# Pre-normalised graph layer: capped neighbour maximum, projection and residual

A Trainium2 kernel in raw Bass, and a series of changes to it. Each change is traced through the code, then its result is given.

The kernel walks eight batches as four pairs, with one half of many buffers for each parity. The Scalar engine turns adjacency tiles into masks, computes the layer-norm sums and copies results out of PSUM, while Pool finishes the normalisation, shares with it the splitting of `h` into three bf16 parts and adds the skip input. The Tensor engine transposes masks, ranks each neighbour within its group, gathers one neighbour level at a time through one-hot matmuls and projects the result. The Vector engine caps rows at 25 neighbours, builds the one-hots and folds each gathered level into `agg` by a maximum. The engines are ordered against each other by counting semaphores, and `level` counts folded and gathered levels across all batches.

## The reference

~~~python
import numpy as np
import jax
import jax.numpy as jnp
def _softmax(x, axis=-1):
    return jax.nn.softmax(x, axis=axis)
def _gelu(x):
    return jax.nn.gelu(x, approximate=True)
def _silu(x):
    return jax.nn.silu(x)
def _sigmoid(x):
    return jax.nn.sigmoid(x)
def _layernorm(x, axis=-1, eps=1e-05):
    m = jnp.mean(x, axis=axis, keepdims=True)
    v = jnp.var(x, axis=axis, keepdims=True)
    return (x - m) / jnp.sqrt(v + eps)
def _scatter_add(tgt, idx, src, axis=0):
    return tgt.at[idx].add(src)
def _segment_sum(src, seg, n):
    return jax.ops.segment_sum(src, seg, n)
kernel_name = 'mk_adj_preln_d1_adj_r2_2fc3c0'
def setup_inputs(seed: int=0):
    np.random.seed(seed)
    _w = jnp.asarray
    def _rec_inputs():
        import jax
        import jax.numpy as jnp
        _gk = jax.random.key(seed)
        x = -0.0005146 + 1 * jax.random.normal(jax.random.fold_in(_gk, 1), (8, 1024, 128), jnp.float32)
        _w = (1.0 + jnp.arange(1024, dtype=jnp.float32)) ** (-0.5)
        _w = _w / _w.mean()
        _pij = jnp.clip(0.0078125 * _w[:, None] * _w[None, :], 0.0, 1.0)
        _a = jax.random.uniform(jax.random.fold_in(_gk, 2), (8, 1024, 1024)) < _pij
        adj = _a.astype(jnp.int32)
        return (x, adj)
    x, adj = _rec_inputs()
    def _L0_gnn_setup():
        import jax, jax.numpy as jnp
        import numpy as np
        B, N, C, OUT, S = (4, 1024, 128, 128, 25)
        DENSITY = 0.008
        key = jax.random.key(seed)
        kA, kX, kW = jax.random.split(key, 3)
        A = jax.random.bernoulli(kA, DENSITY, (B, N, N)).astype(jnp.int32)
        X = jax.random.normal(kX, (B, N, C), dtype=jnp.float32)
        W = jax.random.normal(kW, (2 * C, OUT), dtype=jnp.float32) * np.float32(1.0 / np.sqrt(2 * C))
        b = jnp.zeros((OUT,), dtype=jnp.float32)
        return {'A': A, 'X': X, 'W': W, 'b': b}
    _L0_gnn_all = _L0_gnn_setup()
    _L0_gnn_in = {k: v for k, v in _L0_gnn_all.items() if k in ('W', 'b')}
    del _L0_gnn_all
    return {'x': x, 'adj': adj, 'L0_gnn_W': _L0_gnn_in['W'], 'L0_gnn_b': _L0_gnn_in['b']}
def reference(x, adj, L0_gnn_W, L0_gnn_b):
    import jax
    import jax.numpy as jnp
    def _L0_gnn_ref(A, X, W, b):
        import jax, jax.numpy as jnp
        import numpy as np
        B, N, C, OUT, S = (4, 1024, 128, 128, 25)
        DENSITY = 0.008
        mask = A != 0
        neg_inf = jnp.float32(-jnp.inf)
        pri = -jnp.arange(N, dtype=jnp.float32)
        scores = jnp.where(mask, pri, neg_inf)
        vals, idx = jax.lax.top_k(scores, S)
        valid = vals > neg_inf
        feats = jax.vmap(lambda x, i: x[i])(X, idx)
        feats = jnp.where(valid[..., None], feats, neg_inf)
        agg = feats.max(axis=2)
        degree = mask.sum(axis=-1)
        agg = jnp.where((degree <= S)[..., None], jnp.maximum(agg, 0.0), agg)
        h = jnp.concatenate([X, agg], axis=-1)
        out = jax.nn.relu(jnp.einsum('bnf,fo->bno', h, W) + b)
        return out
    h = jnp.maximum(_layernorm(x, axis=-1), 0.0)
    x = x + _L0_gnn_ref(adj, h, L0_gnn_W, L0_gnn_b)
    return x
_drawn_inputs = setup_inputs
def setup_inputs(seed=0):
    import zlib
    import numpy as np
    out = dict(_drawn_inputs(seed))
    spreads = {'L0_gnn_b': (0.0, 0.1)}
    factors = {}
    for name, (base, spread) in spreads.items():
        noise = np.random.default_rng([zlib.crc32(name.encode()), seed]).standard_normal(out[name].shape)
        drawn = base * np.exp(spread * noise) if base else spread * noise
        out[name] = jnp.asarray(drawn.astype(out[name].dtype))
    for name, factor in factors.items():
        out[name] = (out[name] * factor).astype(out[name].dtype)
    return out
~~~

## The kernel

This version passes the check below.

~~~python
from contextlib import ExitStack, nullcontext
import concourse.bass as bass
from concourse import mybir
F32 = mybir.dt.float32
BF16 = mybir.dt.bfloat16
I32 = mybir.dt.int32
ALU = mybir.AluOpType
ACT = mybir.ActivationFunctionType
AX = mybir.AxisListType
def gnn_layer(nc, x, adj, w, bias, out):
    P = 128
    NBATCH, N, C = x.shape
    OUT = w.shape[1]
    Q = N // P
    TILES = N // P
    SAMPLES = 25
    EPS = 1e-5
    PARTS = 3
    MARK = 128.0
    MIN_LEVELS = 3
    KVALS = 32
    SLOTS = 4
    PAIRS = NBATCH // 2
    LAST = PAIRS - 1
    N_CONSTS = 11
    x_v = x.rearrange("b (p q) c -> b p (q c)", q=Q)
    out_v = out.rearrange("b (p q) c -> b p (q c)", q=Q)
    adj_v = adj.rearrange("b (t p) j -> b t p j", p=P)
    ctx = ExitStack()
    with ctx:
        def sb(name, shape, dt):
            return ctx.enter_context(nc.sbuf_tensor(name, shape, dt))
        def ps(name, shape, dt):
            return ctx.enter_context(nc.psum_tensor(name, shape, dt))
        def sem(name):
            return ctx.enter_context(nc.semaphore(name))
        ident_b = sb("ident_b", [P, P], BF16)
        ident_f = sb("ident_f", [P, P], F32)
        rank_w = sb("rank_w", [P, P], BF16)
        ones_row = sb("ones_row", [P, N], BF16)
        level_val = sb("level_val", [P, KVALS], F32)
        half = sb("half", [P, Q], F32)
        w_sb = sb("w_sb", [P, 2, OUT], F32)
        bias_row = sb("bias_row", [1, OUT], F32)
        ones_f = sb("ones_f", [1, P], F32)
        adj_in = sb("adj_in", [P, SLOTS, N], I32)
        sign = sb("sign", [P, 2, N], BF16)
        mask = sb("mask", [P, 2, TILES, N], BF16)
        degree = sb("degree", [P, 2, TILES], F32)
        degree_all = sb("degree_all", [P, 2, TILES], F32)
        degree_int = sb("degree_int", [P, 2, TILES], I32)
        prefix = sb("prefix", [P, N], BF16)
        mask_t = sb("mask_t", [P, 2, Q, P], BF16)
        rank = sb("rank", [P, 2, TILES, Q * P], BF16)
        count_max = sb("count_max", [P, 2, TILES], F32)
        count_all = sb("count_all", [P, 2, TILES], F32)
        levels_int = sb("levels_int", [P, 2, TILES], I32)
        x_in = sb("x_in", [P, 2, Q, C], F32)
        x_skip = sb("x_skip", [P, 2, Q, C], F32)
        trash = sb("trash", [P, Q, C], BF16)
        neg_mean = sb("neg_mean", [P, Q], F32)
        sq_sum = sb("sq_sum", [P, Q], F32)
        var_eps = sb("var_eps", [P, Q], F32)
        rstd = sb("rstd", [P, Q], F32)
        h_norm = sb("h_norm", [P, Q, C], F32)
        h = sb("h", [P, 2, Q, C], F32)
        h_parts = sb("h_parts", [P, 2, PARTS, Q, C], BF16)
        h_rest = sb("h_rest", [P, Q, C], F32)
        h_t = sb("h_t", [P, 2, Q, P], F32)
        onehot = sb("onehot", [P, 2, Q, P], BF16)
        level_top = sb("level_top", [P, 2, P], F32)
        agg = sb("agg", [P, 2, N], F32)
        relu = sb("relu", [P, Q, OUT], F32)
        y = sb("y", [P, 2, Q, OUT], F32)
        gathered = ps("gathered", [P, 2, Q, P], F32)
        mask_tp = ps("mask_tp", [P, Q, P], BF16)
        rank_ps = ps("rank_ps", [P, Q, P], F32)
        misc = ps("misc", [P, 512], F32)
        counts = misc[:, 0:TILES * Q].rearrange("p (t q) -> p t q", q=Q)
        def projection():
            return misc[:, P:P + OUT]
        s_passed = {e: sem("passed_" + e) for e in ("SP", "Activation", "Pool", "DVE", "PE")}
        s_consts = sem("consts")
        s_weights = sem("weights")
        s_x = [sem(f"x_loaded{k}") for k in range(2)]
        s_skip = [sem(f"x_skip_loaded{k}") for k in range(2)]
        s_adj = [sem(f"adj_loaded{k}") for k in range(SLOTS)]
        s_stored = [sem(f"stored{k}") for k in range(2)]
        s_signed = sem("signed")
        s_masked = sem("masked")
        s_deg_all = sem("degree_all_done")
        s_deg_int = sem("degree_int_done")
        s_capped = sem("capped")
        s_transposed = sem("mask_transposed")
        s_mask_t = sem("mask_t_copied")
        s_ranked = sem("ranked")
        s_counted = sem("counted")
        s_rank_sb = sem("rank_copied")
        s_cmax = sem("count_max_done")
        s_call = sem("count_all_done")
        s_levels = sem("levels_known")
        s_mean = sem("neg_mean_done")
        s_sq = sem("sq_sum_done")
        s_var = sem("var_done")
        s_rstd = sem("rstd_done")
        s_norm = sem("h_norm_done")
        s_h = sem("h_done")
        s_hi = sem("h_hi_done")
        s_rest = sem("h_rest_done")
        s_mid = sem("h_mid_done")
        s_lo = sem("h_lo_done")
        s_h_tp = sem("h_transposed")
        s_h_t = sem("h_t_copied")
        s_onehot = sem("onehot_ready")
        s_gathered = sem("level_gathered")
        s_top = sem("level_top_done")
        s_agg = sem("agg_ready")
        s_proj = sem("projected")
        s_relu = sem("relu_done")
        s_y = sem("y_ready")
        block = ctx.enter_context(nc.Block())
        def number(pair, par):
            return 2 * pair + par
        def following(pair, par):
            return (pair, 1) if par == 0 else (pair + 1, 0)
        def previous(pair, par):
            return (pair, 0) if par == 1 else (pair - 1, 1)
        def where(eng, cond):
            return nullcontext() if cond is True else eng.If(cond)
        def earlier(n):
            return n if type(n) is int else n & 0xFFFF
        def wait_alone(eng, semaphore, value):
            eng.wait_ge(semaphore, value)
            if type(value) is not int:
                eng.sem_inc(s_passed[eng.engine.name], 1)
        def has_next(pair, par):
            return True if par == 0 else pair < LAST
        def has_second_next(pair, par):
            return pair < LAST
        def has_previous(pair, par):
            return True if par == 1 else pair > 0
        @block.sync
        def _(sp):
            def existing(b):
                return b if type(b) is int else nc.s_assert_within(
                    b, 0, NBATCH - 1, skip_runtime_bounds_check_because="the loop's branches bound it")
            def load_x(pair, par):
                sp.dma_start(x_in[:, par, :, :].rearrange("p q c -> p (q c)"),
                             x_v[existing(number(pair, par))]).then_inc(s_x[par], 16)
            def load_tile(b, t):
                sp.dma_start(adj_in[:, t % SLOTS, :], adj_v[existing(b), t]).then_inc(s_adj[t % SLOTS], 16)
            for t in range(SLOTS):
                load_tile(0, t)
            load_x(0, 0)
            sp.dma_start(w_sb[:, :, :], w.rearrange("(g p) o -> p g o", p=P)).then_inc(s_weights, 16)
            sp.dma_start(bias_row[:, :], bias.rearrange("(a o) -> a o", a=1)).then_inc(s_weights, 16)
            load_x(0, 1)
            for u in range(SLOTS, 2 * TILES):
                sp.wait_ge(s_signed, u - SLOTS + 1)
                load_tile(u // TILES, u % TILES)
            with sp.Fori(0, PAIRS) as pair:
                for par in range(2):
                    b = number(pair, par)
                    with where(sp, pair > 0):
                        wait_alone(sp, s_y, earlier(b - 1))
                    sp.dma_start(x_skip[:, par, :, :].rearrange("p q c -> p (q c)"),
                                 x_v[b]).then_inc(s_skip[par], 16)
                    with where(sp, has_second_next(pair, par)):
                        wait_alone(sp, s_norm, b + 1)
                        load_x(pair + 1, par)
                        for t in range(TILES):
                            wait_alone(sp, s_signed, TILES * (b + 2) + t - SLOTS + 1)
                            load_tile(b + 2, t)
                    with where(sp, has_previous(pair, par)):
                        sp.wait_ge(s_y, earlier(b))
                        sp.dma_start(out_v[existing(b - 1)], y[:, 1 - par, :, :].rearrange("p q c -> p (q c)")
                                     ).then_inc(s_stored[1 - par], 16)
            sp.wait_ge(s_y, NBATCH)
            sp.dma_start(out_v[NBATCH - 1], y[:, 1, :, :].rearrange("p q c -> p (q c)")).then_inc(s_stored[1], 16)
            for par in range(2):
                sp.wait_ge(s_stored[par], 16 * PAIRS)
        @block.scalar
        def _(act):
            def mask_tile(pair, par, t):
                act.wait_ge(s_adj[t % SLOTS], 16 * (TILES // SLOTS * number(pair, par) + t // SLOTS + 1))
                nc.scalar.activation(sign[:, t % 2, :], adj_in[:, t % SLOTS, :], ACT.Sign).then_inc(s_signed, 1)
                act.wait_ge(s_signed, TILES * number(pair, par) + t + 1)
                nc.scalar.activation(mask[:, par, t, :], sign[:, t % 2, :], ACT.Square,
                                     accum_out=degree[:, par, t:t + 1]).then_inc(s_masked, 1)
            def mask_t_copy(b, t, first=False):
                u = TILES * b + t
                if not first:
                    act.wait_ge(s_counted, u - 1)
                act.wait_ge(s_transposed, u + 1)
                nc.scalar.activation(mask_t[:, t % 2, :, :], mask_tp[:, :, :], ACT.Copy).then_inc(s_mask_t, 1)
            def rank_copy(b, par, t):
                act.wait_ge(s_ranked, TILES * b + t + 1)
                nc.scalar.activation(rank[:, par, t, :], rank_ps[:, :, :].rearrange("p q n -> p (q n)"),
                                     ACT.Copy).then_inc(s_rank_sb, 1)
            def norm_stats(pair, par):
                act.wait_ge(s_x[par], 16 * (pair + 1))
                for q in range(Q):
                    last = nc.scalar.activation(trash[:, q, :], x_in[:, par, q, :], ACT.Copy, scale=-1.0 / C,
                                                accum_out=neg_mean[:, q:q + 1])
                last.then_inc(s_mean, 1)
                act.wait_ge(s_mean, number(pair, par) + 1)
                for q in range(Q):
                    last = nc.scalar.activation(trash[:, q, :], x_in[:, par, q, :], ACT.Square,
                                                bias=neg_mean[:, q:q + 1], accum_out=sq_sum[:, q:q + 1])
                last.then_inc(s_sq, 1)
            def h_and_hi(b, par):
                act.wait_ge(s_norm, b + 1)
                nc.scalar.activation(h[:, par, :, :], h_norm[:, :, :], ACT.Relu).then_inc(s_h, 1)
                act.wait_ge(s_h, b + 1)
                nc.scalar.activation(h_parts[:, par, 0, :, :], h[:, par, :, :], ACT.Copy).then_inc(s_hi, 1)
            def h_mid(b, par):
                act.wait_ge(s_rest, b + 1)
                nc.scalar.activation(h_parts[:, par, 1, :, :], h_rest[:, :, :], ACT.Copy).then_inc(s_mid, 1)
            def relu_copy(b, s):
                act.wait_ge(s_proj, earlier(TILES * b + s + 1))
                nc.scalar.activation(relu[:, s, :], projection(), ACT.Relu).then_inc(s_relu, 1)
            for t in range(TILES):
                mask_tile(0, 0, t)
            norm_stats(0, 0)
            for t in range(TILES):
                mask_t_copy(0, t, first=t < 2)
                if t >= 1:
                    rank_copy(0, 0, t - 1)
                if t == 2:
                    h_and_hi(0, 0)
                if t == 5:
                    h_mid(0, 0)
            rank_copy(0, 0, TILES - 1)
            for t in range(TILES):
                mask_tile(0, 1, t)
            with act.Fori(0, PAIRS) as pair:
                for par in range(2):
                    b = number(pair, par)
                    act.wait_ge(s_h_tp, b + 1)
                    nc.scalar.activation(h_t[:, par, :, :], rank_ps[:, :, :], ACT.Copy).then_inc(s_h_t, 1)
                    with where(act, has_next(pair, par)):
                        norm_stats(*following(pair, par))
                    with where(act, has_previous(pair, par)):
                        wait_alone(act, s_agg, earlier(b))
                    for s in range(TILES):
                        with where(act, has_next(pair, par)):
                            mask_t_copy(b + 1, s)
                        with where(act, has_second_next(pair, par)):
                            mask_tile(pair + 1, par, s)
                        with where(act, has_next(pair, par)):
                            rank_copy(b + 1, 1 - par, s)
                            if s == 2:
                                h_and_hi(b + 1, 1 - par)
                            if s == 5:
                                h_mid(b + 1, 1 - par)
                        if s == 0:
                            with where(act, pair > 0):
                                wait_alone(act, s_y, earlier(b - 1))
                        with where(act, has_previous(pair, par)):
                            relu_copy(b - 1, s)
            act.wait_ge(s_y, NBATCH - 1)
            for s in range(TILES):
                relu_copy(NBATCH - 1, s)
        @block.gpsimd
        def _(pool):
            nc.gpsimd.memset(ident_b[:, :], 0.0).then_inc(s_consts, 1)
            nc.gpsimd.memset(ident_f[:, :], 0.0).then_inc(s_consts, 1)
            nc.gpsimd.memset(rank_w[:, :], 1.0).then_inc(s_consts, 1)
            nc.gpsimd.memset(ones_row[:, :], 1.0).then_inc(s_consts, 1)
            nc.gpsimd.memset(ones_f[:, :], 1.0).then_inc(s_consts, 1)
            nc.gpsimd.memset(half[:, :], -0.5).then_inc(s_consts, 1)
            nc.gpsimd.iota(level_val[:, :], pattern=[[1, KVALS]], base=int(MARK), channel_multiplier=0,
                           allow_small_or_imprecise_dtypes=True).then_inc(s_consts, 1)
            wait_alone(pool, s_consts, 7)
            for m in (ident_b, ident_f):
                nc.gpsimd.affine_select(out=m[:, :], in_=m[:, :], compare_op=ALU.not_equal, fill=1.0, base=0,
                                        pattern=[[-1, P]], channel_multiplier=1).then_inc(s_consts, 1)
            nc.gpsimd.affine_select(out=rank_w[:, :], in_=rank_w[:, :], compare_op=ALU.is_gt, fill=0.0, base=0,
                                    pattern=[[1, P]], channel_multiplier=-1).then_inc(s_consts, 1)
            wait_alone(pool, s_consts, 10)
            nc.gpsimd.affine_select(out=rank_w[:, :], in_=rank_w[:, :], compare_op=ALU.not_equal, fill=MARK,
                                    base=0, pattern=[[1, P]], channel_multiplier=-1).then_inc(s_consts, 1)
            all_max = bass.bass_isa.ReduceOp.max
            def degrees(b, par):
                wait_alone(pool, s_masked, TILES * b + TILES)
                nc.gpsimd.partition_all_reduce(degree_all[:, par, :], degree[:, par, :], P, all_max
                                               ).then_inc(s_deg_all, 1)
                wait_alone(pool, s_deg_all, b + 1)
                nc.gpsimd.tensor_copy(degree_int[:, par, :], degree_all[:, par, :]).then_inc(s_deg_int, 1)
            def levels(b, par):
                wait_alone(pool, s_cmax, b + 1)
                nc.gpsimd.partition_all_reduce(count_all[:, par, :], count_max[:, par, :], P, all_max
                                               ).then_inc(s_call, 1)
                wait_alone(pool, s_call, b + 1)
                nc.gpsimd.tensor_copy(levels_int[:, par, :], count_all[:, par, :]).then_inc(s_levels, 1)
            def normalise(b, par):
                wait_alone(pool, s_sq, b + 1)
                nc.gpsimd.tensor_scalar(var_eps[:, :], sq_sum[:, :], 1.0 / C, EPS, ALU.mult, ALU.add
                                        ).then_inc(s_var, 1)
                wait_alone(pool, s_var, b + 1)
                nc.gpsimd.tensor_tensor(rstd[:, :], var_eps[:, :], half[:, :], ALU.pow).then_inc(s_rstd, 1)
                wait_alone(pool, s_rstd, b + 1)
                for q in range(Q):
                    last = nc.gpsimd.tensor_scalar(h_norm[:, q, :], x_in[:, par, q, :], neg_mean[:, q:q + 1],
                                                   rstd[:, q:q + 1], ALU.add, ALU.mult)
                last.then_inc(s_norm, 1)
            def split(b, par):
                wait_alone(pool, s_hi, b + 1)
                nc.gpsimd.tensor_tensor(h_rest[:, :, :], h[:, par, :, :], h_parts[:, par, 0, :, :],
                                        ALU.subtract).then_inc(s_rest, 1)
                wait_alone(pool, s_mid, b + 1)
                nc.gpsimd.tensor_tensor(h_parts[:, par, 2, :, :], h_rest[:, :, :], h_parts[:, par, 1, :, :],
                                        ALU.subtract).then_inc(s_lo, 1)
            def add_skip(pair, par):
                wait_alone(pool, s_relu, earlier(TILES * number(pair, par) + TILES))
                wait_alone(pool, s_skip[par], earlier(16 * (pair + 1)))
                nc.gpsimd.tensor_tensor(y[:, par, :, :], relu[:, :, :], x_skip[:, par, :, :], ALU.add
                                        ).then_inc(s_y, 1)
            degrees(0, 0)
            normalise(0, 0)
            split(0, 0)
            levels(0, 0)
            degrees(1, 1)
            with pool.Fori(0, PAIRS) as pair:
                for par in range(2):
                    b = number(pair, par)
                    with where(pool, has_next(pair, par)):
                        normalise(b + 1, 1 - par)
                        split(b + 1, 1 - par)
                    with where(pool, has_previous(pair, par)):
                        before, _ = previous(pair, par)
                        with where(pool, before > 0):
                            wait_alone(pool, s_stored[1 - par], earlier(16 * before))
                        add_skip(*previous(pair, par))
                    with where(pool, has_next(pair, par)):
                        levels(b + 1, 1 - par)
                    with where(pool, has_second_next(pair, par)):
                        degrees(b + 2, par)
            wait_alone(pool, s_stored[1], 16 * (PAIRS - 1))
            add_skip(PAIRS - 1, 1)
        def load_counts(engine, counts_int, least, most):
            return nc.values_load_multi_w_load_instructions(
                counts_int, engines=[engine.engine], min_val=least, max_val=most,
                skip_runtime_bounds_check_because="a row has at most N neighbours")[1]
        @block.vector
        def _(dve):
            level = dve.alloc_register("levels_folded")
            dve.reg_mov(level, 0)
            def cap(b, par):
                wait_alone(dve, s_deg_int, b + 1)
                largest = load_counts(nc.vector, degree_int[0:1, par, :], 0, N)
                for t in range(TILES):
                    with dve.If(largest[t] > SAMPLES):
                        nc.vector.tensor_tensor_scan(prefix[:, :], ones_row[:, :], mask[:, par, t, :], 0.0,
                                                     ALU.mult, ALU.add)
                        dve.drain()
                        nc.vector.scalar_tensor_tensor(mask[:, par, t, :], prefix[:, :], float(SAMPLES),
                                                       mask[:, par, t, :], ALU.is_le, ALU.mult)
                        dve.drain()
            def make_onehot(par, t, k, buf):
                nc.vector.tensor_scalar(onehot[:, bass.ds(buf, 1), :, :].rearrange("p a q n -> p (a q n)"),
                                        rank[:, par, t, :], level_val[:, bass.ds(k, 1)], None,
                                        ALU.is_equal).then_inc(s_onehot, 1)
            def fold_level(par, t, ahead):
                now = dve.snap(level)
                buf = dve.snap(now % 2)
                dve.wait_ge(s_gathered, now + 1)
                nc.vector.tensor_reduce(level_top[:, bass.ds(buf, 1), :].rearrange("p a n -> p (a n)"),
                                        gathered[:, bass.ds(buf, 1), :, :].rearrange("p a q n -> p (a n) q"),
                                        AX.X, ALU.max).then_inc(s_top, 1)
                if ahead is not None:
                    make_onehot(par, *ahead, buf)
                dve.wait_ge(s_top, now + 1)
                here = agg[:, par, P * t:P * (t + 1)]
                last = nc.vector.tensor_tensor(here, here,
                                               level_top[:, bass.ds(buf, 1), :].rearrange("p a n -> p (a n)"),
                                               ALU.max)
                dve.reg_add(level, level, 1)
                return last
            def count_maxima(b, par):
                dve.wait_ge(s_counted, TILES * b + TILES)
                nc.vector.tensor_reduce(count_max[:, par, :], counts, AX.X, ALU.max)
                dve.drain()
                nc.vector.tensor_scalar(count_max[:, par, :], count_max[:, par, :], float(MIN_LEVELS), None,
                                        ALU.max).then_inc(s_cmax, 1)
            dve.wait_ge(s_consts, N_CONSTS)
            cap(0, 0)
            nc.vector.memset(agg[:, 0, :], 0.0).then_inc(s_capped, 1)
            count_maxima(0, 0)
            with dve.Fori(0, PAIRS) as pair:
                for par in range(2):
                    b = number(pair, par)
                    with where(dve, has_next(pair, par)):
                        cap(b + 1, 1 - par)
                    with where(dve, pair > 0):
                        wait_alone(dve, s_proj, earlier(TILES * (b - 1)))
                    nc.vector.memset(agg[:, par, :], 0.0).then_inc(s_capped, 1)
                    wait_alone(dve, s_rank_sb, TILES * b + TILES)
                    wait_alone(dve, s_levels, b + 1)
                    n_levels = list(load_counts(nc.vector, levels_int[0:1, par, :], MIN_LEVELS, SAMPLES))
                    odd = dve.snap(sum(n_levels[1:], n_levels[0]) % 2)
                    n_levels[-1] = dve.snap(n_levels[-1] + odd)
                    make_onehot(par, 0, 0, 0)
                    make_onehot(par, 0, 1, 1)
                    wait_alone(dve, s_capped, b + 2)
                    for t in range(TILES):
                        with dve.Fori(0, n_levels[t] - 2) as k:
                            fold_level(par, t, (t, k + 2))
                        for k in range(2):
                            last = fold_level(par, t, (t + 1, k) if t + 1 < TILES else None)
                    last.then_inc(s_agg, 1)
                    with where(dve, has_next(pair, par)):
                        with where(dve, has_previous(pair, par)):
                            wait_alone(dve, s_relu, earlier(TILES * b))
                        count_maxima(b + 1, 1 - par)
        @block.tensor
        def _(pe):
            level = pe.alloc_register("levels_gathered")
            pe.reg_mov(level, 0)
            def transpose_tile(b, par, t, first=False):
                if not first:
                    pe.wait_ge(s_mask_t, TILES * b + t)
                for q in range(Q):
                    last = nc.tensor.transpose(mask_tp[:, q, :], mask[:, par, t, q:N:Q], ident_b[:, :])
                last.then_inc(s_transposed, 1)
            def rank_tile(b, t):
                u = TILES * b + t
                pe.wait_ge(s_mask_t, u + 1)
                for g in range(2):
                    last = nc.tensor.matmul(rank_ps[:, g * Q // 2:(g + 1) * Q // 2, :], rank_w[:, :],
                                            mask_t[:, t % 2, g * Q // 2:(g + 1) * Q // 2, :], start=True, stop=True)
                last.then_inc(s_ranked, 1)
                for q in range(Q):
                    last = nc.tensor.matmul(counts[:, t, q:q + 1], mask_t[:, t % 2, q, :], ones_row[:, 0:1],
                                            start=True, stop=True)
                last.then_inc(s_counted, 1)
            def project(b, par, s):
                o = projection()
                nc.tensor.matmul(o, ones_f[:, :], bias_row[:, :], start=True, stop=False)
                nc.tensor.matmul(o, h_t[:, par, s, :], w_sb[:, 0, :], start=False, stop=False)
                nc.tensor.matmul(o, agg[:, par, s:N:Q], w_sb[:, 1, :], start=False, stop=True).then_inc(s_proj, 1)
            def gather_level(par, buf, now):
                pe.wait_ge(s_onehot, now + buf + 1)
                for q in range(Q):
                    for part in range(PARTS):
                        last = nc.tensor.matmul(gathered[:, buf, q, :], h_parts[:, par, part, q, :],
                                                onehot[:, buf, q, :], start=(part == 0), stop=(part == PARTS - 1))
                last.then_inc(s_gathered, 1)
            pe.wait_ge(s_consts, N_CONSTS)
            pe.wait_ge(s_capped, 1)
            for t in range(TILES):
                transpose_tile(0, 0, t, first=t == 0)
                if t >= 1:
                    if t >= 2:
                        pe.wait_ge(s_rank_sb, t - 1)
                    rank_tile(0, t - 1)
            pe.wait_ge(s_rank_sb, TILES - 1)
            rank_tile(0, TILES - 1)
            pe.wait_ge(s_weights, 32)
            with pe.Fori(0, PAIRS) as pair:
                for par in range(2):
                    b = number(pair, par)
                    pe.wait_ge(s_h, b + 1)
                    pe.wait_ge(s_rank_sb, TILES * b + TILES)
                    for q in range(Q):
                        last = nc.tensor.transpose(rank_ps[:, q, :], h[:, par, q, :], ident_f[:, :])
                    last.then_inc(s_h_tp, 1)
                    with where(pe, has_next(pair, par)):
                        wait_alone(pe, s_capped, b + 2)
                    wait_alone(pe, s_lo, b + 1)
                    wait_alone(pe, s_levels, b + 1)
                    n_levels = load_counts(nc.tensor, levels_int[0:1, par, :], MIN_LEVELS, SAMPLES)
                    n_pairs = pe.snap((sum(n_levels[1:], n_levels[0]) + 1) // 2)
                    for s in range(TILES):
                        with where(pe, has_next(pair, par)):
                            transpose_tile(b + 1, 1 - par, s)
                        with pe.Fori(n_pairs * s // TILES, n_pairs * (s + 1) // TILES):
                            now = pe.snap(level)
                            for buf in range(2):
                                gather_level(par, buf, now)
                            pe.reg_add(level, level, 2)
                        with where(pe, pair > 0 if s == 0 else has_previous(pair, par)):
                            wait_alone(pe, s_relu, earlier(TILES * (b - 1) + s))
                        if s == 0:
                            wait_alone(pe, s_cmax, b + 1)
                        with where(pe, has_next(pair, par)):
                            if s == 0:
                                pe.wait_ge(s_h_t, b + 1)
                            else:
                                pe.wait_ge(s_rank_sb, TILES * (b + 1) + s)
                            rank_tile(b + 1, s)
                        with where(pe, has_previous(pair, par)):
                            if s == 0:
                                pe.wait_ge(s_agg, earlier(b))
                            project(b - 1, 1 - par, s)
            pe.wait_ge(s_agg, NBATCH)
            pe.wait_ge(s_h_t, NBATCH)
            for s in range(TILES):
                pe.wait_ge(s_relu, TILES * (NBATCH - 1) + s)
                project(NBATCH - 1, 1, s)
def kernel(x, adj, L0_gnn_W, L0_gnn_b):
    import numpy as np
    import concourse.bacc as bacc
    from concourse import mybir
    from concourse.bass_utils import run_bass_kernel_spmd
    nc = bacc.Bacc("TRN2", target_bir_lowering=False, num_devices=1)
    arrays, args = {}, []
    for name, a in (("x", x), ("adj", adj), ("w", L0_gnn_W), ("bias", L0_gnn_b)):
        a = np.ascontiguousarray(a)
        arrays[name] = a
        args.append(nc.dram_tensor(name, a.shape, mybir.dt.from_np(a.dtype), kind="ExternalInput").ap())
    args.append(nc.dram_tensor("out", arrays["x"].shape, mybir.dt.float32, kind="ExternalOutput").ap())
    gnn_layer(nc, *args)
    result = run_bass_kernel_spmd(nc, [arrays], core_ids=[0])
    return result.results[0]["out"]
~~~

## The check

Each version is built for the chip and then run in the instruction-level simulator with its race detector on. The run must end, and the outputs must be finite and agree with the reference within bounds. A version can fail by a data race (a PSUM bank conflict among them), a semaphore race, a deadlock, NaN or inf, wrong values, a read of memory that it has not written, or a refusal by the build. The simulator fills memory that was never written with NaN and refuses most reads of bytes that still belong to an earlier tile.

## Change 1, to the kernel above

~~~diff
--- before.py
+++ after.py
@@ -305,15 +305,15 @@
                                                    rstd[:, q:q + 1], ALU.add, ALU.mult)
                 last.then_inc(s_norm, 1)
             def split(b, par):
-                wait_alone(pool, s_hi, b + 1)
+                pool.wait_ge(s_hi, b + 1)
                 nc.gpsimd.tensor_tensor(h_rest[:, :, :], h[:, par, :, :], h_parts[:, par, 0, :, :],
                                         ALU.subtract).then_inc(s_rest, 1)
-                wait_alone(pool, s_mid, b + 1)
+                pool.wait_ge(s_mid, b + 1)
                 nc.gpsimd.tensor_tensor(h_parts[:, par, 2, :, :], h_rest[:, :, :], h_parts[:, par, 1, :, :],
                                         ALU.subtract).then_inc(s_lo, 1)
             def add_skip(pair, par):
-                wait_alone(pool, s_relu, earlier(TILES * number(pair, par) + TILES))
-                wait_alone(pool, s_skip[par], earlier(16 * (pair + 1)))
+                pool.wait_ge(s_relu, earlier(TILES * number(pair, par) + TILES))
+                pool.wait_ge(s_skip[par], earlier(16 * (pair + 1)))
                 nc.gpsimd.tensor_tensor(y[:, par, :, :], relu[:, :, :], x_skip[:, par, :, :], ALU.add
                                         ).then_inc(s_y, 1)
             degrees(0, 0)
@@ -330,13 +330,13 @@
                     with where(pool, has_previous(pair, par)):
                         before, _ = previous(pair, par)
                         with where(pool, before > 0):
-                            wait_alone(pool, s_stored[1 - par], earlier(16 * before))
+                            pool.wait_ge(s_stored[1 - par], earlier(16 * before))
                         add_skip(*previous(pair, par))
                     with where(pool, has_next(pair, par)):
                         levels(b + 1, 1 - par)
                     with where(pool, has_second_next(pair, par)):
                         degrees(b + 2, par)
-            wait_alone(pool, s_stored[1], 16 * (PAIRS - 1))
+            pool.wait_ge(s_stored[1], 16 * (PAIRS - 1))
             add_skip(PAIRS - 1, 1)
         def load_counts(engine, counts_int, least, most):
             return nc.values_load_multi_w_load_instructions(
~~~

The change replaces `wait_alone` with a bare `pool.wait_ge` in `split`, in `add_skip` and on both `s_stored` waits, so Pool no longer increments its `s_passed` semaphore after them. Two things are to be checked: whether the back-to-back waits on `s_relu` and `s_skip[par]` both hold back the addition into `y`, and whether the conditional `s_stored` wait still precedes the overwriting of `y`.

`wait_alone` issues `eng.wait_ge(semaphore, value)` and, for a register value only, adds an increment of `s_passed`. No line waits on any `s_passed`, so the removed increments released nobody. `s_relu` rises by 8 per batch, so `TILES * number(pair, par) + TILES` stands for all eight `relu_copy` calls of that batch. `s_skip[par]` rises by 16 per pair, so `16 * (pair + 1)` stands for this pair's load. Both waits precede the addition in Pool's in-order stream, each on its own semaphore, so it needs both. In `split`, `s_hi` and `s_mid` still stand directly before their subtractions.

The addition overwrites a half of `y` that SP stores with 16 on `s_stored`. In the loop `before` is the previous batch's pair, and `16 * before` counts every earlier store from that half. The conditional body closes before `add_skip(*previous(pair, par))`, so the sequencer passes its wait first; with `before` equal to 0 nothing was stored from there. The tail's value, 48, is an int, for which `wait_alone` added no increment anyway.

Verdict: it passes the check.

Result: the version passed the check.

## Change 2, to the kernel above

~~~diff
--- before.py
+++ after.py
@@ -394,7 +394,7 @@
                         cap(b + 1, 1 - par)
                     with where(dve, pair > 0):
                         wait_alone(dve, s_proj, earlier(TILES * (b - 1)))
-                    nc.vector.memset(agg[:, par, :], 0.0).then_inc(s_capped, 1)
+                    dve.drain().then_inc(s_capped, 1)
                     wait_alone(dve, s_rank_sb, TILES * b + TILES)
                     wait_alone(dve, s_levels, b + 1)
                     n_levels = list(load_counts(nc.vector, levels_int[0:1, par, :], MIN_LEVELS, SAMPLES))
~~~

Inside the Vector engine's pair loop, the change replaces the zeroing of `agg[:, par, :]` with a drain that carries the `s_capped` increment. Two things are to be checked: whether `agg[:, par, :]` holds a valid starting value for each batch when `fold_level` first takes a maximum with it, and whether `s_capped` still rises only after `cap` has finished writing `mask`.

`agg` has two halves, and its writers are the two memsets and the maximum in `fold_level`. The memset before the loop covers `agg[:, 0, :]` only. The one inside the loop covered `agg[:, par, :]`, and so was the only line that zeroed half 1. In batch 0 the folds start from the half zeroed before the loop. In batch 1, `par` is 1, and the first `fold_level(par, 0, ...)` sets `here` to `agg[:, 1, 0:128]` and passes it to `tensor_tensor(here, here, ...)` as an input. No instruction has written those bytes.

A second fault follows later: batch 2 would start its maxima from batch 0's results in half 0. Batch 1 comes first, so the unwritten half is met first.

`s_capped` itself stays right. The Trainium skill's PSUM page states that a drain waits for the engine to go fully idle, so the increment follows every `mask` write of `cap`, and the count still reaches `b + 2`. What fails is the starting value: batch 1 takes its first maximum with memory never written.

Verdict: it reads memory that it has not written, or goes out of bounds.

Result: the version read memory that it had not written, or went out of bounds.

~~~text
RuntimeError: Attempt to read data for sbuf tensor agg (id: 41) accessed memory that's uninitialized
~~~

## Change 3, to the kernel above

~~~diff
--- before.py
+++ after.py
@@ -17,7 +17,7 @@
     EPS = 1e-5
     PARTS = 3
     MARK = 128.0
-    MIN_LEVELS = 3
+    MIN_LEVELS = 4
     KVALS = 32
     SLOTS = 4
     PAIRS = NBATCH // 2
@@ -113,7 +113,6 @@
         s_h_t = sem("h_t_copied")
         s_onehot = sem("onehot_ready")
         s_gathered = sem("level_gathered")
-        s_top = sem("level_top_done")
         s_agg = sem("agg_ready")
         s_proj = sem("projected")
         s_relu = sem("relu_done")
@@ -358,25 +357,31 @@
                                                        mask[:, par, t, :], ALU.is_le, ALU.mult)
                         dve.drain()
             def make_onehot(par, t, k, buf):
+                key = MARK + k if type(k) is int else level_val[:, bass.ds(k, 1)]
                 nc.vector.tensor_scalar(onehot[:, bass.ds(buf, 1), :, :].rearrange("p a q n -> p (a q n)"),
-                                        rank[:, par, t, :], level_val[:, bass.ds(k, 1)], None,
-                                        ALU.is_equal).then_inc(s_onehot, 1)
-            def fold_level(par, t, ahead):
+                                        rank[:, par, t, :], key, None, ALU.is_equal).then_inc(s_onehot, 1)
+            def tile_agg(par, t):
+                return agg[:, par, P * t:P * (t + 1)]
+            def level_top_of(buf):
+                return level_top[:, bass.ds(buf, 1), :].rearrange("p a n -> p (a n)")
+            def fold_level(par, t, ahead, first=False, pending=None):
                 now = dve.snap(level)
                 buf = dve.snap(now % 2)
+                other = dve.snap((now + 1) % 2)
                 dve.wait_ge(s_gathered, now + 1)
-                nc.vector.tensor_reduce(level_top[:, bass.ds(buf, 1), :].rearrange("p a n -> p (a n)"),
+                nc.vector.tensor_reduce(tile_agg(par, t) if first else level_top_of(buf),
                                         gathered[:, bass.ds(buf, 1), :, :].rearrange("p a q n -> p (a n) q"),
-                                        AX.X, ALU.max).then_inc(s_top, 1)
+                                        AX.X, ALU.max)
+                if pending is not None:
+                    if ahead is None:
+                        dve.drain()
+                    else:
+                        dve.wait_ge(s_onehot, now + 2)
+                    nc.vector.tensor_tensor(tile_agg(par, pending), tile_agg(par, pending),
+                                            level_top_of(other), ALU.max)
                 if ahead is not None:
                     make_onehot(par, *ahead, buf)
-                dve.wait_ge(s_top, now + 1)
-                here = agg[:, par, P * t:P * (t + 1)]
-                last = nc.vector.tensor_tensor(here, here,
-                                               level_top[:, bass.ds(buf, 1), :].rearrange("p a n -> p (a n)"),
-                                               ALU.max)
                 dve.reg_add(level, level, 1)
-                return last
             def count_maxima(b, par):
                 dve.wait_ge(s_counted, TILES * b + TILES)
                 nc.vector.tensor_reduce(count_max[:, par, :], counts, AX.X, ALU.max)
@@ -385,7 +390,7 @@
                                         ALU.max).then_inc(s_cmax, 1)
             dve.wait_ge(s_consts, N_CONSTS)
             cap(0, 0)
-            nc.vector.memset(agg[:, 0, :], 0.0).then_inc(s_capped, 1)
+            dve.drain().then_inc(s_capped, 1)
             count_maxima(0, 0)
             with dve.Fori(0, PAIRS) as pair:
                 for par in range(2):
@@ -394,7 +399,7 @@
                         cap(b + 1, 1 - par)
                     with where(dve, pair > 0):
                         wait_alone(dve, s_proj, earlier(TILES * (b - 1)))
-                    nc.vector.memset(agg[:, par, :], 0.0).then_inc(s_capped, 1)
+                    dve.drain().then_inc(s_capped, 1)
                     wait_alone(dve, s_rank_sb, TILES * b + TILES)
                     wait_alone(dve, s_levels, b + 1)
                     n_levels = list(load_counts(nc.vector, levels_int[0:1, par, :], MIN_LEVELS, SAMPLES))
@@ -402,13 +407,17 @@
                     n_levels[-1] = dve.snap(n_levels[-1] + odd)
                     make_onehot(par, 0, 0, 0)
                     make_onehot(par, 0, 1, 1)
-                    wait_alone(dve, s_capped, b + 2)
                     for t in range(TILES):
-                        with dve.Fori(0, n_levels[t] - 2) as k:
-                            fold_level(par, t, (t, k + 2))
+                        fold_level(par, t, (t, 2), first=True, pending=t - 1 if t else None)
+                        fold_level(par, t, (t, 3))
+                        with dve.If(n_levels[t] > MIN_LEVELS):
+                            with dve.Fori(4, n_levels[t]) as k:
+                                fold_level(par, t, (t, k), pending=t)
                         for k in range(2):
-                            last = fold_level(par, t, (t + 1, k) if t + 1 < TILES else None)
-                    last.then_inc(s_agg, 1)
+                            fold_level(par, t, (t + 1, k) if t + 1 < TILES else None, pending=t)
+                    dve.drain()
+                    last = tile_agg(par, TILES - 1)
+                    nc.vector.tensor_tensor(last, last, level_top_of(1), ALU.max).then_inc(s_agg, 1)
                     with where(dve, has_next(pair, par)):
                         with where(dve, has_previous(pair, par)):
                             wait_alone(dve, s_relu, earlier(TILES * b))
~~~

The change drops `s_top` and the `agg` memsets, has each tile's first level reduced straight into `agg`, and defers every other level's maximum to the following fold, or for a batch's last level to a closing `tensor_tensor`. Two things are to be checked: whether the `s_onehot` wait or drain ensures that `level_top_of(other)` is complete when read, and whether that read has finished before the next fold's `tensor_reduce` overwrites the slot.

Two `make_onehot` calls precede a batch's folds, and the fold at count `now` issues the next one, raising `s_onehot` to `now + 3`. A wait for `now + 2` is therefore met by the `make_onehot` of fold `now - 1`, which stands behind that fold's `tensor_reduce` in a strict FIFO queue. `level_top_of(other)` is complete when read. The last two folds of a batch use a drain instead, which covers the same write.

Now take tile 0 of batch 0. Fold 0 reduces into `agg`. Fold 1 writes slot 1. Fold 2 writes slot 0, reads slot 1 in its `tensor_tensor`, and issues `make_onehot`. Fold 3 waits for `s_gathered` to reach 4 and then writes slot 1. For that gather the Tensor engine waited for `s_onehot` at 4, which fold 1 supplied. Fold 2's `make_onehot` supplies 5, and nothing before that write awaits it.

So no wait or drain separates fold 2's read of slot 1 from fold 3's write. On a chip the FIFO queue runs `make_onehot`, 1024 elements, between them, so the rule broken is the race detector's.

Verdict: it fails with a data race.

Result: the version failed with a data race.

~~~text
RaceCondition: Single-core race (core 0)
WRITE(level_top) without proper synchronization with prior op READ(level_top) which is DVE instruction #14, but this WRITE is only synchronized with DVE instructions through #12.
Prior Instruction I-1861 : DVE TensorTensor out=[dt.float32@agg_set:[[2048, 128], [1, 128]]] in=[dt.float32@agg_set:[[2048, 128], [1, 128]], dt.float32@level_top_set:R[DVE_tmp_1868][[256, 128], [1, 128]]] op=AluOpType.max 
Current Instruction I-1843 : DVE TensorReduce out=[dt.float32@level_top_set:R[DVE_tmp_1856][[256, 128], [1, 128]]] in=[dt.float32@gathered_set:R[DVE_tmp_1850][[2048, 128], [1, 128], [128, 8]]] op=AluOpType.max axis=AxisListType.X 
~~~

## Change 4, to the kernel above

~~~diff
--- before.py
+++ after.py
@@ -496,7 +496,8 @@
             pe.wait_ge(s_agg, NBATCH)
             pe.wait_ge(s_h_t, NBATCH)
             for s in range(TILES):
-                pe.wait_ge(s_relu, TILES * (NBATCH - 1) + s)
+                if s >= 2:
+                    pe.wait_ge(s_relu, TILES * (NBATCH - 1) + s - 1)
                 project(NBATCH - 1, 1, s)
 def kernel(x, adj, L0_gnn_W, L0_gnn_b):
     import numpy as np
~~~

In the Tensor engine's closing loop, the change removes the `s_relu` wait for the first two projections and makes each later one wait for one fewer `relu_copy`. Two things are to be checked: whether `relu_copy` has finished reading `projection()` before the next `project` overwrites it, and whether the preceding batch's last `relu_copy` is ordered before the first closing `project`.

There is one `projection()` region, `misc[:, P:P + OUT]`, in a single 2 KiB bank. Each `project` overwrites it and each `relu_copy` reads it. Before closing projection `s`, the reads to be finished are the 56 of batches 0 to 6 and `s` of batch 7. For `s` from 2 upwards the new wait asks for `56 + s - 1`, one short, and for `s` equal to 1 there is none. Those projections may overwrite a slice still being read, but `s` equal to 0 runs first.

Inside the loop, the last projection is batch 6, slice 7. Before it the Tensor engine waited for `s_relu` at 55, which covers reads through slice 6. The slice 7 read waits on that last projection. After it come only `s_agg` at 8 and `s_h_t` at 8. The `h_t` copy of batch 7 precedes batch 6's `relu_copy` calls in the Scalar queue, and the Vector engine's `s_agg` chain for batch 7 never waits for that last read.

Thus the first closing matmul may write `misc` while the Scalar engine reads batch 6's slice 7 in the same bank and partitions.

Verdict: it fails with a data race.

Result: the version failed with a data race.

~~~text
PsumBankConflict: PSUM bank conflict (core 0): PE WRITE(misc) and the earlier Activation READ(misc) both use PSUM bank 7, partitions 0-31, and nothing orders them: the earlier instruction is Activation instruction #472 and engine PE is only synchronized with Activation instructions through #471. Two engines may not access one 2048-byte PSUM bank within the same 32-partition quadrant at the same time, reads included and whether or not their bytes overlap (here partitions 0-127 on Activation and 0-127 on PE): the bank is one single-ported RAM per partition and the hardware does not arbitrate. On trn2 the NEFF runs to completion and NRT reports TRAINIUM_NC_ERROR_TYPE_PSUM_COLLISION (NRT_EXEC_COMPLETED_WITH_ERR, code 1004), a colliding read can return corrupted data and a colliding Activation or DVE write is mostly dropped; measured for every pairing of a PE write, an Activation read or write and a DVE read or write in one block, clean across quadrants and across banks. Order the two with a semaphore wait, or put them on different banks. (neuron-cc's scheduler fences such pairs, in a pass concourse does not run; Tile serializes the accesses to each PSUM bank.)
[cut]
~~~

## Change 5, to the kernel above

~~~diff
--- before.py
+++ after.py
@@ -358,10 +358,14 @@
                                                        mask[:, par, t, :], ALU.is_le, ALU.mult)
                         dve.drain()
             def make_onehot(par, t, k, buf):
+                key = MARK + k if type(k) is int else level_val[:, bass.ds(k, 1)]
                 nc.vector.tensor_scalar(onehot[:, bass.ds(buf, 1), :, :].rearrange("p a q n -> p (a q n)"),
-                                        rank[:, par, t, :], level_val[:, bass.ds(k, 1)], None,
-                                        ALU.is_equal).then_inc(s_onehot, 1)
-            def fold_level(par, t, ahead):
+                                        rank[:, par, t, :], key, None, ALU.is_equal).then_inc(s_onehot, 1)
+            def tile_agg(par, t):
+                return agg[:, par, P * t:P * (t + 1)]
+            def level_top_of(buf):
+                return level_top[:, bass.ds(buf, 1), :].rearrange("p a n -> p (a n)")
+            def fold_level(par, t, ahead, first=False, pending=None):
                 now = dve.snap(level)
                 buf = dve.snap(now % 2)
                 dve.wait_ge(s_gathered, now + 1)
~~~

The change makes `make_onehot` compare with an immediate when `k` is a Python integer, and adds two helpers and two optional `fold_level` parameters that nothing uses yet. Two things are to be checked: whether `MARK + k` equals the value that the `level_val` column supplied, and whether the loop's `k + 2` still selects its `level_val` column through a register.

`level_val` is an fp32 iota with `base=int(MARK)`, step 1 and `channel_multiplier=0`, so column `k` holds `128 + k` in every partition. The Python integers that reach `make_onehot` are 0 and 1, from the two calls before the tile loop and from `(t + 1, k)` in `range(2)`. Their immediates are 128.0 and 129.0. An instruction immediate is fp32, and `rank` holds small integers that bf16 represents exactly below 256, so `ALU.is_equal` gives the same ones and zeros. The increment of `s_onehot` is kept on the same instruction.

In the level loop, `k` comes from `dve.Fori`, so `k + 2` is a register expression and `type(k) is int` is false. It still selects `level_val[:, bass.ds(k, 1)]`. The loop's values run from 2 to at most 25, inside the 32 columns, and `dve.wait_ge(s_consts, N_CONSTS)` at 11 orders the iota before them.

`tile_agg` and `level_top_of` are never called, and `first` and `pending` keep their defaults. `fold_level` emits the same reduce, waits and maximum.

Verdict: it passes the check.

Result: the version passed the check.

## Change 6, on top of change 5

~~~diff
--- before.py
+++ after.py
@@ -17,7 +17,7 @@
     EPS = 1e-5
     PARTS = 3
     MARK = 128.0
-    MIN_LEVELS = 3
+    MIN_LEVELS = 4
     KVALS = 32
     SLOTS = 4
     PAIRS = NBATCH // 2
@@ -113,7 +113,6 @@
         s_h_t = sem("h_t_copied")
         s_onehot = sem("onehot_ready")
         s_gathered = sem("level_gathered")
-        s_top = sem("level_top_done")
         s_agg = sem("agg_ready")
         s_proj = sem("projected")
         s_relu = sem("relu_done")
@@ -368,19 +367,21 @@
             def fold_level(par, t, ahead, first=False, pending=None):
                 now = dve.snap(level)
                 buf = dve.snap(now % 2)
+                other = dve.snap(1 - buf)
                 dve.wait_ge(s_gathered, now + 1)
-                nc.vector.tensor_reduce(level_top[:, bass.ds(buf, 1), :].rearrange("p a n -> p (a n)"),
+                nc.vector.tensor_reduce(tile_agg(par, t) if first else level_top_of(buf),
                                         gathered[:, bass.ds(buf, 1), :, :].rearrange("p a q n -> p (a n) q"),
-                                        AX.X, ALU.max).then_inc(s_top, 1)
+                                        AX.X, ALU.max)
+                if pending is not None:
+                    if ahead is None:
+                        dve.drain()
+                    else:
+                        dve.wait_ge(s_onehot, now + 2)
+                    nc.vector.tensor_tensor(tile_agg(par, pending), tile_agg(par, pending),
+                                            level_top_of(other), ALU.max)
                 if ahead is not None:
                     make_onehot(par, *ahead, buf)
-                dve.wait_ge(s_top, now + 1)
-                here = agg[:, par, P * t:P * (t + 1)]
-                last = nc.vector.tensor_tensor(here, here,
-                                               level_top[:, bass.ds(buf, 1), :].rearrange("p a n -> p (a n)"),
-                                               ALU.max)
                 dve.reg_add(level, level, 1)
-                return last
             def count_maxima(b, par):
                 dve.wait_ge(s_counted, TILES * b + TILES)
                 nc.vector.tensor_reduce(count_max[:, par, :], counts, AX.X, ALU.max)
@@ -389,7 +390,7 @@
                                         ALU.max).then_inc(s_cmax, 1)
             dve.wait_ge(s_consts, N_CONSTS)
             cap(0, 0)
-            nc.vector.memset(agg[:, 0, :], 0.0).then_inc(s_capped, 1)
+            dve.drain().then_inc(s_capped, 1)
             count_maxima(0, 0)
             with dve.Fori(0, PAIRS) as pair:
                 for par in range(2):
@@ -398,7 +399,7 @@
                         cap(b + 1, 1 - par)
                     with where(dve, pair > 0):
                         wait_alone(dve, s_proj, earlier(TILES * (b - 1)))
-                    nc.vector.memset(agg[:, par, :], 0.0).then_inc(s_capped, 1)
+                    dve.drain().then_inc(s_capped, 1)
                     wait_alone(dve, s_rank_sb, TILES * b + TILES)
                     wait_alone(dve, s_levels, b + 1)
                     n_levels = list(load_counts(nc.vector, levels_int[0:1, par, :], MIN_LEVELS, SAMPLES))
@@ -406,13 +407,17 @@
                     n_levels[-1] = dve.snap(n_levels[-1] + odd)
                     make_onehot(par, 0, 0, 0)
                     make_onehot(par, 0, 1, 1)
-                    wait_alone(dve, s_capped, b + 2)
                     for t in range(TILES):
-                        with dve.Fori(0, n_levels[t] - 2) as k:
-                            fold_level(par, t, (t, k + 2))
+                        fold_level(par, t, (t, 2), first=True, pending=t - 1 if t else None)
+                        fold_level(par, t, (t, 3))
+                        with dve.If(n_levels[t] > MIN_LEVELS):
+                            with dve.Fori(4, n_levels[t]) as k:
+                                fold_level(par, t, (t, k), pending=t)
                         for k in range(2):
-                            last = fold_level(par, t, (t + 1, k) if t + 1 < TILES else None)
-                    last.then_inc(s_agg, 1)
+                            fold_level(par, t, (t + 1, k) if t + 1 < TILES else None, pending=t)
+                    dve.drain()
+                    last = tile_agg(par, TILES - 1)
+                    nc.vector.tensor_tensor(last, last, level_top_of(1), ALU.max).then_inc(s_agg, 1)
                     with where(dve, has_next(pair, par)):
                         with where(dve, has_previous(pair, par)):
                             wait_alone(dve, s_relu, earlier(TILES * b))
~~~

The change drops `s_top` and the `agg` memsets, reduces each tile's first level into `agg`, and defers the other maxima by one fold, reading `level_top` at `dve.snap(1 - buf)`. Two things are to be checked: whether that expression builds and selects the preceding fold's completed slot, and whether `tensor_tensor` has finished reading a `level_top` slot before the next `tensor_reduce` overwrites it.

`buf` is `dve.snap(now % 2)`, so `1 - buf` is plain integer arithmetic on a snapped value, of the same kind as the `n_levels[t] - 2` that the version it starts from gives to `dve.Fori`. It yields the opposite slot, the one that fold `now - 1` reduced into. `s_onehot` at `now + 2` is raised by that fold's `make_onehot`, queued behind its `tensor_reduce`, so the slot is complete when read.

Reuse is another matter, because there are two slots and the read now comes one fold late. In batch 0, fold 1 fills slot 1, and fold 2's `tensor_tensor` reads it while slot 0 is the fresh one. Fold 3 must then reduce into slot 1. Its only wait before that reduce is `s_gathered` at 4, and `gather_level` for that level waited for `s_onehot` at 4, raised in fold 1. That says nothing of fold 2's instructions. `s_top` is gone, and there is no drain on this path.

Fold 3's write of slot 1 is therefore unordered against fold 2's read. In a chip's FIFO queue `make_onehot` runs between them, so it is the race detector's rule that is broken.

Verdict: it fails with a data race.

Result: the version failed with a data race.

~~~text
RaceCondition: Single-core race (core 0)
WRITE(level_top) without proper synchronization with prior op READ(level_top) which is DVE instruction #14, but this WRITE is only synchronized with DVE instructions through #12.
Prior Instruction I-1861 : DVE TensorTensor out=[dt.float32@agg_set:[[2048, 128], [1, 128]]] in=[dt.float32@agg_set:[[2048, 128], [1, 128]], dt.float32@level_top_set:R[DVE_tmp_1870][[256, 128], [1, 128]]] op=AluOpType.max 
Current Instruction I-1843 : DVE TensorReduce out=[dt.float32@level_top_set:R[DVE_tmp_1856][[256, 128], [1, 128]]] in=[dt.float32@gathered_set:R[DVE_tmp_1850][[2048, 128], [1, 128], [128, 8]]] op=AluOpType.max axis=AxisListType.X 
~~~

## Change 7, to the kernel above

~~~diff
--- before.py
+++ after.py
@@ -241,7 +241,7 @@
                     with where(act, has_next(pair, par)):
                         norm_stats(*following(pair, par))
                     with where(act, has_previous(pair, par)):
-                        wait_alone(act, s_agg, earlier(b))
+                        act.wait_ge(s_agg, earlier(b))
                     for s in range(TILES):
                         with where(act, has_next(pair, par)):
                             mask_t_copy(b + 1, s)
@@ -255,7 +255,7 @@
                                 h_mid(b + 1, 1 - par)
                         if s == 0:
                             with where(act, pair > 0):
-                                wait_alone(act, s_y, earlier(b - 1))
+                                act.wait_ge(s_y, earlier(b - 1))
                         with where(act, has_previous(pair, par)):
                             relu_copy(b - 1, s)
             act.wait_ge(s_y, NBATCH - 1)
@@ -271,35 +271,35 @@
             nc.gpsimd.memset(half[:, :], -0.5).then_inc(s_consts, 1)
             nc.gpsimd.iota(level_val[:, :], pattern=[[1, KVALS]], base=int(MARK), channel_multiplier=0,
                            allow_small_or_imprecise_dtypes=True).then_inc(s_consts, 1)
-            wait_alone(pool, s_consts, 7)
+            pool.wait_ge(s_consts, 7)
             for m in (ident_b, ident_f):
                 nc.gpsimd.affine_select(out=m[:, :], in_=m[:, :], compare_op=ALU.not_equal, fill=1.0, base=0,
                                         pattern=[[-1, P]], channel_multiplier=1).then_inc(s_consts, 1)
             nc.gpsimd.affine_select(out=rank_w[:, :], in_=rank_w[:, :], compare_op=ALU.is_gt, fill=0.0, base=0,
                                     pattern=[[1, P]], channel_multiplier=-1).then_inc(s_consts, 1)
-            wait_alone(pool, s_consts, 10)
+            pool.wait_ge(s_consts, 10)
             nc.gpsimd.affine_select(out=rank_w[:, :], in_=rank_w[:, :], compare_op=ALU.not_equal, fill=MARK,
                                     base=0, pattern=[[1, P]], channel_multiplier=-1).then_inc(s_consts, 1)
             all_max = bass.bass_isa.ReduceOp.max
             def degrees(b, par):
-                wait_alone(pool, s_masked, TILES * b + TILES)
+                pool.wait_ge(s_masked, TILES * b + TILES)
                 nc.gpsimd.partition_all_reduce(degree_all[:, par, :], degree[:, par, :], P, all_max
                                                ).then_inc(s_deg_all, 1)
-                wait_alone(pool, s_deg_all, b + 1)
+                pool.wait_ge(s_deg_all, b + 1)
                 nc.gpsimd.tensor_copy(degree_int[:, par, :], degree_all[:, par, :]).then_inc(s_deg_int, 1)
             def levels(b, par):
-                wait_alone(pool, s_cmax, b + 1)
+                pool.wait_ge(s_cmax, b + 1)
                 nc.gpsimd.partition_all_reduce(count_all[:, par, :], count_max[:, par, :], P, all_max
                                                ).then_inc(s_call, 1)
-                wait_alone(pool, s_call, b + 1)
+                pool.wait_ge(s_call, b + 1)
                 nc.gpsimd.tensor_copy(levels_int[:, par, :], count_all[:, par, :]).then_inc(s_levels, 1)
             def normalise(b, par):
-                wait_alone(pool, s_sq, b + 1)
+                pool.wait_ge(s_sq, b + 1)
                 nc.gpsimd.tensor_scalar(var_eps[:, :], sq_sum[:, :], 1.0 / C, EPS, ALU.mult, ALU.add
                                         ).then_inc(s_var, 1)
-                wait_alone(pool, s_var, b + 1)
+                pool.wait_ge(s_var, b + 1)
                 nc.gpsimd.tensor_tensor(rstd[:, :], var_eps[:, :], half[:, :], ALU.pow).then_inc(s_rstd, 1)
-                wait_alone(pool, s_rstd, b + 1)
+                pool.wait_ge(s_rstd, b + 1)
                 for q in range(Q):
                     last = nc.gpsimd.tensor_scalar(h_norm[:, q, :], x_in[:, par, q, :], neg_mean[:, q:q + 1],
                                                    rstd[:, q:q + 1], ALU.add, ALU.mult)
~~~

The change replaces `wait_alone` with a bare `wait_ge` for two conditional Scalar engine waits and for Pool's waits in the constants setup, `degrees`, `levels` and `normalise`. Two things are to be checked: whether the `s_agg` and `s_y` waits still protect `rank` and `relu` from early overwriting, and whether each Pool wait still holds back the instruction that reads the awaited data.

Apart from its definition, `s_passed` occurs only in `wait_alone`, and no line waits on it, so the dropped increments order nothing. At batch `b`, `rank_copy(b + 1, 1 - par, s)` overwrites the `rank` half that batch `b - 1` used. `s_agg` rises once per batch, on the last maximum, behind all of that batch's `make_onehot` reads in the strict FIFO queue, so `earlier(b)` covers them. Likewise `s_y` at `b - 1` means that `add_skip` has read `relu` for batch `b - 2`. Both waits stand in the Scalar stream before the copies they guard; the skipped cases are first uses.

On Pool, 6 memsets and one iota give 7, and three `affine_select` calls give 10; these values are ints, so no increment existed there. In `degrees`, `s_masked` at `8 * b + 8` precedes the reduce and `s_deg_all` at `b + 1` precedes the copy. `levels` and `normalise` keep the same pairing, one increment per batch. The Trainium skill's GPSIMD page requires a wait on the producer's semaphore where a Pool instruction reads partitions that another core wrote, and each of these waits is still there.

Verdict: it passes the check.

Result: the version passed the check.

## Change 8, on top of change 5

~~~diff
--- before.py
+++ after.py
@@ -17,7 +17,8 @@
     EPS = 1e-5
     PARTS = 3
     MARK = 128.0
-    MIN_LEVELS = 3
+    MIN_LEVELS = 4
+    TOPS = 4
     KVALS = 32
     SLOTS = 4
     PAIRS = NBATCH // 2
@@ -68,7 +69,7 @@
         h_rest = sb("h_rest", [P, Q, C], F32)
         h_t = sb("h_t", [P, 2, Q, P], F32)
         onehot = sb("onehot", [P, 2, Q, P], BF16)
-        level_top = sb("level_top", [P, 2, P], F32)
+        level_top = sb("level_top", [P, TOPS, P], F32)
         agg = sb("agg", [P, 2, N], F32)
         relu = sb("relu", [P, Q, OUT], F32)
         y = sb("y", [P, 2, Q, OUT], F32)
@@ -113,7 +114,6 @@
         s_h_t = sem("h_t_copied")
         s_onehot = sem("onehot_ready")
         s_gathered = sem("level_gathered")
-        s_top = sem("level_top_done")
         s_agg = sem("agg_ready")
         s_proj = sem("projected")
         s_relu = sem("relu_done")
@@ -363,24 +363,27 @@
                                         rank[:, par, t, :], key, None, ALU.is_equal).then_inc(s_onehot, 1)
             def tile_agg(par, t):
                 return agg[:, par, P * t:P * (t + 1)]
-            def level_top_of(buf):
-                return level_top[:, bass.ds(buf, 1), :].rearrange("p a n -> p (a n)")
+            def level_top_of(k):
+                return level_top[:, bass.ds(k, 1), :].rearrange("p a n -> p (a n)")
             def fold_level(par, t, ahead, first=False, pending=None):
                 now = dve.snap(level)
                 buf = dve.snap(now % 2)
+                top = dve.snap(now % TOPS)
+                top_before = dve.snap((now + TOPS - 1) % TOPS)
                 dve.wait_ge(s_gathered, now + 1)
-                nc.vector.tensor_reduce(level_top[:, bass.ds(buf, 1), :].rearrange("p a n -> p (a n)"),
+                nc.vector.tensor_reduce(tile_agg(par, t) if first else level_top_of(top),
                                         gathered[:, bass.ds(buf, 1), :, :].rearrange("p a q n -> p (a n) q"),
-                                        AX.X, ALU.max).then_inc(s_top, 1)
+                                        AX.X, ALU.max)
+                if pending is not None:
+                    if ahead is None:
+                        dve.drain()
+                    else:
+                        dve.wait_ge(s_onehot, now + 2)
+                    nc.vector.tensor_tensor(tile_agg(par, pending), tile_agg(par, pending),
+                                            level_top_of(top_before), ALU.max)
                 if ahead is not None:
                     make_onehot(par, *ahead, buf)
-                dve.wait_ge(s_top, now + 1)
-                here = agg[:, par, P * t:P * (t + 1)]
-                last = nc.vector.tensor_tensor(here, here,
-                                               level_top[:, bass.ds(buf, 1), :].rearrange("p a n -> p (a n)"),
-                                               ALU.max)
                 dve.reg_add(level, level, 1)
-                return last
             def count_maxima(b, par):
                 dve.wait_ge(s_counted, TILES * b + TILES)
                 nc.vector.tensor_reduce(count_max[:, par, :], counts, AX.X, ALU.max)
@@ -389,7 +392,7 @@
                                         ALU.max).then_inc(s_cmax, 1)
             dve.wait_ge(s_consts, N_CONSTS)
             cap(0, 0)
-            nc.vector.memset(agg[:, 0, :], 0.0).then_inc(s_capped, 1)
+            dve.drain().then_inc(s_capped, 1)
             count_maxima(0, 0)
             with dve.Fori(0, PAIRS) as pair:
                 for par in range(2):
@@ -398,7 +401,7 @@
                         cap(b + 1, 1 - par)
                     with where(dve, pair > 0):
                         wait_alone(dve, s_proj, earlier(TILES * (b - 1)))
-                    nc.vector.memset(agg[:, par, :], 0.0).then_inc(s_capped, 1)
+                    dve.drain().then_inc(s_capped, 1)
                     wait_alone(dve, s_rank_sb, TILES * b + TILES)
                     wait_alone(dve, s_levels, b + 1)
                     n_levels = list(load_counts(nc.vector, levels_int[0:1, par, :], MIN_LEVELS, SAMPLES))
@@ -406,13 +409,17 @@
                     n_levels[-1] = dve.snap(n_levels[-1] + odd)
                     make_onehot(par, 0, 0, 0)
                     make_onehot(par, 0, 1, 1)
-                    wait_alone(dve, s_capped, b + 2)
                     for t in range(TILES):
-                        with dve.Fori(0, n_levels[t] - 2) as k:
-                            fold_level(par, t, (t, k + 2))
+                        fold_level(par, t, (t, 2), first=True, pending=t - 1 if t else None)
+                        fold_level(par, t, (t, 3))
+                        with dve.If(n_levels[t] > MIN_LEVELS):
+                            with dve.Fori(4, n_levels[t]) as k:
+                                fold_level(par, t, (t, k), pending=t)
                         for k in range(2):
-                            last = fold_level(par, t, (t + 1, k) if t + 1 < TILES else None)
-                    last.then_inc(s_agg, 1)
+                            fold_level(par, t, (t + 1, k) if t + 1 < TILES else None, pending=t)
+                    dve.drain()
+                    last = tile_agg(par, TILES - 1)
+                    nc.vector.tensor_tensor(last, last, level_top_of(dve.snap((dve.snap(level) + (TOPS - 1)) % TOPS)), ALU.max).then_inc(s_agg, 1)
                     with where(dve, has_next(pair, par)):
                         with where(dve, has_previous(pair, par)):
                             wait_alone(dve, s_relu, earlier(TILES * b))
~~~

The change drops `s_top` and the `agg` memsets, widens `level_top` to `TOPS` slots, reduces each tile's first level into `agg`, and defers the other maxima by one fold. Two things are to be checked: whether the `s_onehot` wait or drain ensures that `level_top_of(top_before)` is complete when read, and whether each slot has been read before a later `tensor_reduce` overwrites it.

Fold `now` raises `s_onehot` to `now + 3` with its `make_onehot`, its final engine instruction. Waiting for `now + 2` thus means that fold `now - 1` has passed its `make_onehot`, and in a strict FIFO queue also its `tensor_reduce` into `now - 1` modulo 4 and its update of `agg`. That slot is `top_before`. A tile's first level goes straight into `agg` at fold f and is read at fold f + 2, whose wait for f + 4 is met in fold f + 1. The batch's last two folds, and the closing maximum, use a drain.

A slot written at fold `now` is read at `now + 1` and written again at `now + 4` at the earliest. That write waits for `s_gathered` at `now + 5`; the gather waited for `s_onehot` at `now + 5`, raised in fold `now + 2`, behind the read. Where that fold makes no one-hot, the next batch's opening calls raise it, later still.

`agg` needs no zeroing, since the first level overwrites it after `s_proj` has reached `8 * (b - 1)`, and the drain raises `s_capped` after `cap`.

Verdict: it passes the check.

Result: the version passed the check.
